# A change to a kernel

A Trainium2 kernel in Tile for eight cores. Each change is traced through the code before it is run; then its result is given, and at the end why.

## The inputs

From the reference program:

~~~python
kernel_name = 'mk_adj_preln_d2_adj_r2_aa0d4d'
~~~

The reference program's inputs, by name, type and shape, before any split over the cores:

~~~text
x: bfloat16 [128, 128, 384]
adj: bfloat16 [128, 128, 128]
L0_gnn_W_left: bfloat16 [2, 384, 384]
L0_gnn_W_right: bfloat16 [2, 384, 384]
L0_gnn_W_lin: bfloat16 [2, 384, 384]
L0_gnn_b_lin: bfloat16 [2, 384]
L0_gnn_ln_a: bfloat16 [2, 384]
L0_gnn_ln_b: bfloat16 [2, 384]
L1_gnn_W_left: bfloat16 [384, 384]
L1_gnn_b_left: bfloat16 [384]
L1_gnn_W_self: bfloat16 [384, 384]
L1_gnn_b_self: bfloat16 [384]
L1_gnn_W_right: bfloat16 [384, 384]
L1_gnn_b_right: bfloat16 [384]
L1_gnn_gamma: bfloat16 [384]
L1_gnn_beta: bfloat16 [384]
~~~

## The kernel

This version passes the check below.

~~~python
from bisect import insort
import numpy as np
import concourse.bass as bass
import concourse.tile as tile
from concourse import mybir
from concourse.libnrt import PhysicalAddress, get_dma_mask_from_physical, logical_to_physical_core_id
BF = mybir.dt.bfloat16
F32 = mybir.dt.float32
AF = mybir.ActivationFunctionType
OP = mybir.AluOpType
AX = mybir.AxisListType
NP = 8
S = 128
H = 384
HX = 386
TEMPER = float(np.sqrt(H))
ORDER = """A0a A0t A1a A1t A0n A0v A0c A2a A2t B0a B0t A1n A1v A3a A3t A1c A2n A2v B0n B0v A2c B1a B1t B1n
B1v A3n A3v A4a A4t B0c B1c C0a C0t A4n A4v A6a A6t C0n C0v A4c C0c B2a B2t A5a A5t A5n A5v A5c
A3c B5a B5t B3a B3t C1a C1t C1n C1v A6n A6v A6c A7a A7t B2n B2v B6a B6t C1c B2c B4a B4t B3n B3v
C2a C2t B5n B5v B5c B3c A7n A7v C3a C3t A7c B6n B6v C2n C2v B7a B7t B6c B4n B4v B4c C3n C3v B7n
B7v C2c C5a C5t C3c C6a C6t B7c C5n C5v C6n C6v C7a C7t C7n C7v C7c C4a C4t C6c C4n C4v C5c C4c""".split()
TAGS = {
    "mm": ("psum", 4), "pu": ("psum", 2), "pt": ("psum", 2), "px": ("psum", 4),
    "st": ("sbuf", 3), "mv": ("sbuf", 3), "r0": ("sbuf", 3), "xn": ("sbuf", 3),
    "adT": ("sbuf", 8), "cm": ("sbuf", 4), "c2": ("sbuf", 2), "am": ("sbuf", 2),
    "hT": ("sbuf", 4), "nT": ("sbuf", 6), "us": ("sbuf", 2), "e": ("sbuf", 3), "a3": ("sbuf", 2),
    "hl": ("sbuf", 3), "hx": ("sbuf", 4), "s": ("sbuf", 3), "q": ("sbuf", 3), "ss": ("sbuf", 3), "sg": ("sbuf", 3), "jk": ("sbuf", 1),
    "zs": ("sbuf", 3), "x2": ("sbuf", 4), "t": ("sbuf", 4), "xb": ("sbuf", 1), "o": ("sbuf", 5),
    "ns": ("sbuf", 2), "mx": ("sbuf", 2), "dm": ("sbuf", 2), "cs": ("sbuf", 2), "nm": ("sbuf", 2), "bs": ("sbuf", 2),
}
ENGINES = ("PE", "DVE", "ACT", "Pool", "NONE", "OUT")
class Buf:
    def __init__(self, tag, shape, dtype, ready=0.0):
        self.tag, self.shape, self.dtype, self.ready = tag, shape, dtype, ready
        self.writers, self.readers = [], []
        self.number = None
        self.tile = None
    def __getitem__(self, key):
        return self.tile[key]
class Task:
    def __init__(self, eng, cost, fn, r, w, prio):
        self.eng, self.cost, self.fn, self.r, self.w, self.prio = eng, cost, fn, r, w, prio
        self.key = self.options = None
        self.deps = set()
        self.end = None
class Graph:
    def __init__(self):
        self.tasks = []
        self.prio = 0.0
    def choose(self, key, options, fn, r=(), w=()):
        eng, cost = options[MODES.get(key, 0)]
        t = self.add(eng, cost, lambda: fn(eng), r, w)
        t.key, t.options = key, options
        return t
    def add(self, eng, cost, fn, r=(), w=()):
        t = Task(eng, cost, fn, list(r), list(w), self.prio)
        for b in r:
            t.deps.update(b.writers)
            if b in w:
                t.deps.update(b.readers)
        for b in r:
            b.readers.append(t)
        for b in w:
            b.writers.append(t)
        t.deps.discard(t)
        t.seq = len(self.tasks)
        self.tasks.append(t)
        return t
    def schedule(self, tags):
        tasks = self.tasks
        ready = {eng: [] for eng in ENGINES}
        free = {eng: 0.0 for eng in ENGINES}
        for t in tasks:
            t.left = len(t.deps)
            t.when = max([b.ready for b in t.r], default=0.0)
            t.next = []
            for b in {*t.r, *t.w}:
                b.left = getattr(b, "left", 0) + 1
                b.ends = {}
        for t in tasks:
            for d in t.deps:
                d.next.append(t)
        for t in tasks:
            if not t.left:
                insort(ready[t.eng], (t.prio, t.seq, t))
        olds = {tag: [] for tag in tags}
        banks = [None] * 8
        live = {}
        done = []
        def released(b, eng):
            w = 0.0
            for e, end in b.ends.items():
                if e != eng and e != "NONE" and eng != "NONE":
                    end += 200.0
                if end > w:
                    w = end
            return w
        def bank_for(eng):
            best, at = None, 0.0
            for i, old in enumerate(banks):
                if old is None:
                    return i, 0.0
                if old.left:
                    continue
                w = released(old, eng)
                if best is None or w < at:
                    best, at = i, w
            return best, at
        def earliest(t):
            when = t.when
            for b in t.w:
                if b.tag is None or b.number is not None:
                    continue
                pool, n = tags[b.tag]
                if pool == "psum":
                    if live.get(b.tag, 0) >= n:
                        return None
                    bank, at = bank_for(t.eng)
                    if bank is None:
                        return None
                else:
                    if len(olds[b.tag]) < n:
                        continue
                    old = olds[b.tag][-n]
                    if old.left:
                        return None
                    at = released(old, t.eng)
                if at > when:
                    when = at
            return when
        while len(done) < len(tasks):
            start, item = None, None
            for eng, items in ready.items():
                f = free[eng]
                if start is not None and f >= start:
                    continue
                for n, it in enumerate(items):
                    if it[2].when >= (start if start is not None else 1e18):
                        continue
                    e = earliest(it[2])
                    if e is None:
                        continue
                    if e < f:
                        e = f
                    if start is None or e < start:
                        start, item = e, it
                    if e <= f:
                        break
            if item is None:
                return None, float("inf")
            t = item[2]
            eng = t.eng
            t.start, t.end = start, start + t.cost
            free[eng] = t.end
            ready[eng].remove(item)
            for b in t.w:
                if b.tag is not None and b.number is None:
                    b.number = len(olds[b.tag])
                    olds[b.tag].append(b)
                    if tags[b.tag][0] == "psum":
                        b.bank, _ = bank_for(eng)
                        banks[b.bank] = b
                        live[b.tag] = live.get(b.tag, 0) + 1
            for b in {*t.r, *t.w}:
                b.left -= 1
                b.ends[eng] = max(t.end, b.ends.get(eng, 0.0))
                if not b.left and b.tag is not None and tags[b.tag][0] == "psum":
                    live[b.tag] -= 1
            for n in t.next:
                lat = latency(eng, n.eng)
                if t.end + lat > n.when:
                    n.when = t.end + lat
                n.left -= 1
                if not n.left:
                    insort(ready[n.eng], (n.prio, n.seq, n))
            done.append(t)
        return done, max(t.end for t in done)
def latency(a, b):
    if "NONE" in (a, b):
        return 0.0
    if a == b:
        return 0.0 if a == "PE" else 130.0
    return 5000.0 if b == "OUT" else 200.0
def mm_cost(n, k=1):
    return k * (n / 1.95 + 2.5)
def act_cost(n, aps=0):
    return 0.714 * n + 125 + 70 * aps
def build(order, K):
    g = Graph()
    nc = K.nc
    pos = {item: float(i) for i, item in enumerate(order)}
    wt = [Buf(None, None, None) for _ in range(5)]
    blb = [Buf(None, None, None) for _ in range(2)]
    bxb = [Buf(None, None, None) for _ in range(3)]
    a0fb = Buf(None, None, None)
    def centre(dst, b, ready):
        raw = Buf(None, None, None, ready)
        def f(s):
            sm = s[:]
            nc.vector.tensor_reduce(out=sm, in_=b(), op=OP.add, axis=AX.X)
            nc.vector.tensor_scalar(out=sm, in0=sm, scalar1=-1.0 / H, scalar2=None, op0=OP.mult)
            nc.vector.tensor_scalar(out=b(), in0=b(), scalar1=sm, scalar2=None, op0=OP.add)
        s = Buf("bs", [128, 1], F32)
        g.add("DVE", 1000, lambda: f(s), r=[raw], w=[s, dst])
    def prep(i):
        raw = Buf(None, None, None, K.ready[f"wn{i}"])
        for c in range(3):
            pt, ns, nm = Buf("mm", [128, 3, 129], F32), Buf("ns", [128, 1], F32), Buf("nm", [128, 1], F32)
            def tr(c=c, pt=pt):
                for k in range(3):
                    nc.tensor.matmul(pt[:, k], lhsT=K.wn(i)[:, k, c * 128:(c + 1) * 128], rhs=K.iden1[:],
                                     start=(k == 0), stop=(k == 2), skip_group_check=True)
            g.add("PE", mm_cost(129, 3), tr, r=[raw], w=[pt])
            g.add("DVE", 70, lambda pt=pt, ns=ns: nc.vector.tensor_reduce(
                out=ns[:], in_=pt[:, :, 128], op=OP.add, axis=AX.X), r=[pt], w=[ns])
            g.add("DVE", 70, lambda ns=ns, nm=nm: nc.vector.tensor_scalar(
                out=nm[:], in0=ns[:], scalar1=1.0 / H, scalar2=None, op0=OP.mult), r=[ns], w=[nm])
            def ev(eng, c=c, pt=pt, nm=nm):
                dst = K.wt[i][:, c].rearrange("p (k o) -> p k o", k=3)
                if eng == "DVE":
                    nc.vector.tensor_scalar(out=dst, in0=pt[:, :, 0:128], scalar1=nm[:], scalar2=None, op0=OP.add)
                else:
                    nc.scalar.activation(dst, pt[:, :, 0:128], AF.Identity, bias=nm[:], scale=1.0)
            g.choose(("W", i, c, 0), [("ACT", 470), ("DVE", 469)], ev, r=[pt, nm], w=[wt[i]])
    def rstd(dst, src, srcbuf, eps, scale, power, b=slice(0, 2), epsbuf=None):
        def f():
            nc.scalar.activation(dst[:, b], src(), AF.Ln, bias=eps(), scale=scale)
            nc.scalar.activation(dst[:, b], dst[:, b], AF.Exp, scale=power)
        g.add("ACT", 350, f, r=[srcbuf] + ([epsbuf] if epsbuf else []), w=[dst])
    def ln_rows(src, srcbuf, pool=False):
        st, mv, r = Buf("st", [128, 2, 6], F32), Buf("mv", [128, 2, 2], F32), Buf("r0", [128, 2], F32)
        xn = Buf("xn", [128, 2, H], BF)
        def stats():
            for b in range(2):
                nc.vector.bn_stats(out=st[:, b], in_=src()[:, b])
            for b in range(2):
                nc.vector.bn_aggr(out=mv[:, b], in_=st[:, b])
        g.add("DVE", 1150, stats, r=[srcbuf], w=[st, mv])
        rstd(r, lambda: mv[:, :, 1], mv, lambda: K.eps5[:], 1.0, -0.5)
        def norm():
            for b in range(2):
                (nc.gpsimd if pool else nc.vector).tensor_scalar(
                    out=xn[:, b], in0=src()[:, b], scalar1=mv[:, b, 0:1],
                    scalar2=r[:, b:b + 1], op0=OP.subtract, op1=OP.mult)
        g.add("Pool" if pool else "DVE", 860 if pool else 580, norm, r=[srcbuf, mv, r], w=[xn])
        return xn
    def transposed(xn, P, ph):
        at(P, ph + "t")
        pt = Buf("pt", [128, 3, 2, 128], BF)
        def f():
            for b in range(2):
                for c in range(3):
                    nc.tensor.transpose(pt[:, c, b], xn[:, b, c * 128:(c + 1) * 128], K.ident[:])
        g.add("PE", mm_cost(128, 6), f, r=[xn], w=[pt])
        return pt
    def relu_T(xn, P, ph):
        pt = transposed(xn, P, ph)
        hT = Buf("hT", [128, 3, 2, 128], BF)
        def f(eng):
            if eng == "ACT":
                nc.scalar.activation(hT[:], pt[:], AF.Relu)
            else:
                nc.vector.tensor_scalar(out=hT[:], in0=pt[:], scalar1=0.0, scalar2=None, op0=OP.max)
        g.choose(("H", "AC".index(ph), P.p, 0), [("ACT", act_cost(768)), ("DVE", 865)], f, r=[pt], w=[hT])
        return hT
    class Pair:
        pass
    pairs = []
    for p in range(NP):
        P = Pair()
        P.p = p
        P.x = Buf(None, None, None, K.ready[f"x{p}"])
        P.a = Buf(None, None, None, K.ready[f"a{p}"])
        pairs.append(P)
    def at(P, part):
        g.prio = pos[f"{part[0]}{P.p}{part[1]}"]
    def masks(P):
        p = P.p
        pt = Buf("pt", [128, 2, 128], BF)
        P.adT = adT = Buf("adT", [128, 2, 128], BF)
        P.cm = cm = Buf("cm", [128, 2, 128], BF)
        c2 = Buf("c2", [128, 2, 128], BF)
        P.am = am = Buf("am", [128, 2, 3, 128], BF)
        at = lambda: K.at(p)
        def tr():
            for b in range(2):
                nc.tensor.transpose(pt[:, b], at()[:, b], K.ident[:])
        g.add("PE", mm_cost(128, 2), tr, r=[P.a], w=[pt])
        def copy(eng):
            nc.scalar.copy(adT[:], pt[:]) if eng == "ACT" else nc.vector.tensor_copy(adT[:], pt[:])
        g.choose(("T", p, 0, 0), [("ACT", act_cost(256)), ("DVE", 335)], copy, r=[pt], w=[adT])
        g.add("Pool", 350, lambda: nc.gpsimd.affine_select(
            out=c2[:], in_=at(), compare_op=OP.is_gt, fill=0.0,
            base=0, pattern=[[0, 2], [1, 128]], channel_multiplier=-1), r=[P.a], w=[c2])
        g.add("Pool", 350, lambda: nc.gpsimd.affine_select(
            out=cm[:], in_=adT[:], compare_op=OP.is_ge, fill=0.0,
            base=0, pattern=[[0, 2], [-1, 128]], channel_multiplier=1), r=[adT], w=[cm])
        g.choose(("M", p, 0, 0), [("Pool", 590), ("DVE", 202)], lambda eng: K.on(eng).tensor_tensor(
            out=cm[:], in0=cm[:], in1=c2[:], op=OP.add), r=[cm, c2], w=[cm])
    def masks_C(P):
        adT, am = P.adT, P.am
        def f():
            for k, op in ((0, OP.is_gt), (1, OP.is_equal)):
                nc.gpsimd.affine_select(out=am[:, :, k], in_=adT[:], compare_op=op, fill=0.0,
                                        base=0, pattern=[[0, 2], [-1, 128]], channel_multiplier=1)
            nc.gpsimd.affine_select(out=am[:, :, 2], in_=adT[:], compare_op=OP.is_gt, fill=0.0,
                                    base=0, pattern=[[0, 2], [1, 128]], channel_multiplier=-1)
        g.add("Pool", 1050, f, r=[adT], w=[am])
    def value_rows(key, hT, b, i, bias, biasbuf, dst, dstbuf):
        mode = MODES.get(key, 0)
        ps = Buf("mm", [128, H], F32)
        def f(eng):
            if mode == 1:
                nc.tensor.matmul(ps[:], lhsT=K.ones[0:1, :], rhs=bias()[0:1, :], start=True, stop=False)
            for k in range(3):
                nc.tensor.matmul(ps[:], lhsT=hT[:, k, b], rhs=K.wt[i][:, k], start=(k == 0 and mode != 1), stop=(k == 2))
        g.choose(key, [("PE", mm_cost(H, n)) for n in (3, 4, 3)], f, r=[hT, wt[i], biasbuf], w=[ps])
        moved = Buf(None, None, None)
        def move(eng):
            if mode:
                nc.scalar.copy(dst(), ps[:])
            else:
                nc.vector.tensor_tensor(out=dst(), in0=ps[:], in1=bias(), op=OP.add)
        g.choose(key, [("DVE", 469), ("ACT", act_cost(H)), ("ACT", act_cost(H))], move, r=[ps], w=[dstbuf, moved])
        def add(eng):
            if mode == 2:
                nc.gpsimd.tensor_tensor(out=dst(), in0=dst(), in1=bias(), op=OP.add)
        g.choose(key, [("NONE", 0), ("NONE", 0), ("Pool", 864)], add, r=[moved], w=[dstbuf])
    def attention_L0(P, l, hT):
        at(P, "AB"[l] + "n")
        wraw = [Buf(None, None, None, K.ready[f"wl{l}"]), Buf(None, None, None, K.ready[f"wr{l}"])]
        nT = [Buf("nT", [128, 2, 2, 128], BF) for _ in range(3)]
        for c in range(3):
            ps = Buf("mm", [128, 2, 2, 128], F32)
            def f(c=c, ps=ps):
                for side, w in enumerate((K.wl[l], K.wr[l])):
                    for k in range(3):
                        nc.tensor.matmul(ps[:, side], lhsT=w[:, k, c * 128:(c + 1) * 128],
                                         rhs=hT[:, k], start=(k == 0), stop=(k == 2))
            g.add("PE", mm_cost(256, 6), f, r=[hT, *wraw], w=[ps])
            g.choose(("N" + "AB"[l], P.p, c, 0), [("ACT", 478), ("DVE", 602)], lambda eng, c=c, ps=ps: (
                nc.scalar.copy if eng == "ACT" else nc.vector.tensor_copy)(nT[c][:], ps[:]), r=[ps], w=[nT[c]])
        hl = Buf("hl", [128, 2, HX], BF)
        g.add("Pool", 40, lambda: nc.gpsimd.memset(hl[:, :, H:HX], 1.0), w=[hl])
        at(P, "AB"[l] + "v")
        for b in range(2):
            value_rows(("AB"[l], P.p, b, 0), hT, b, l, lambda: K.bl[l], blb[l], lambda b=b: hl[:, b, 0:H], hl)
        at(P, "AB"[l] + "n")
        pu = Buf("pu", [128, 2, 2, 128], F32)
        for c in range(3):
            def scores(c=c):
                for b in range(2):
                    nc.tensor.matmul(pu[:, b], lhsT=hT[:, c, b], rhs=nT[c][:, :, b], start=(b == 0 and c == 0),
                                     stop=(c == 2), skip_group_check=True)
            g.add("PE", mm_cost(256, 2), scores, r=[hT, nT[c]], w=[pu])
        us = Buf("us", [128, 2, 128], F32)
        e = Buf("e", [128, 2, 128], BF)
        g.add("DVE", 335, lambda: nc.vector.copy_predicated(pu[:, :, 0], K.m8[:], pu[:, :, 1]), r=[pu], w=[pu])
        g.add("DVE", 335, lambda: nc.vector.tensor_tensor(out=us[:], in0=pu[:, :, 0], in1=P.cm[:], op=OP.mult),
              r=[pu, P.cm], w=[us])
        g.add("ACT", act_cost(256), lambda: nc.scalar.activation(e[:], us[:], AF.Exp, scale=1.0 / TEMPER), r=[us], w=[e])
        g.choose(("E" + "AB"[l], P.p, 0, 0), [("DVE", 202), ("Pool", 590)], lambda eng: K.on(eng).tensor_tensor(
            out=e[:], in0=e[:], in1=P.adT[:], op=OP.mult), r=[e, P.adT], w=[e])
        return e, hl
    def squares(px, q, ss, b):
        jk = Buf("jk", [128, H], BF)
        g.add("ACT", act_cost(H, q is not None) + 93, lambda: nc.scalar.activation(
            jk[:], px[:, 0:H], AF.Square, scale=q[:, b:b + 1] if q else 1.0, accum_out=ss[:, b:b + 1]),
            r=[px] + ([q] if q else []), w=[ss, jk])
    def ctx_L0(P, l, e, hl):
        at(P, "AB"[l] + "c")
        px = [Buf("px", [128, 512], F32) for _ in range(2)]
        s, q, sg = Buf("s", [128, 2], F32), Buf("q", [128, 2], F32), Buf("sg", [128, 2], F32)
        for b in range(2):
            g.add("PE", mm_cost(H + 1, 1), lambda b=b: nc.tensor.matmul(
                px[b][:, 0:H + 1], lhsT=e[:, b], rhs=hl[:, b, 0:H + 1], start=True, stop=True), r=[e, hl], w=[px[b]])
            g.add("DVE", 70, lambda b=b: nc.vector.tensor_scalar(
                out=s[:, b:b + 1], in0=px[b][:, H:H + 1], scalar1=1e-10, scalar2=None, op0=OP.add), r=[px[b]], w=[s])
        g.add("DVE", 80, lambda: nc.vector.reciprocal(q[:], s[:]), r=[s], w=[q])
        ss = Buf("ss", [128, 2], F32)
        for b in range(2):
            squares(px[b], q, ss, b)
        rstd(sg, lambda: ss[:], ss, lambda: K.tiny[:], 1.0 / (H - 1), 0.5)
        g.add("DVE", 70, lambda: nc.vector.scalar_tensor_tensor(out=sg[:], in0=sg[:], scalar=1e-3, in1=s[:],
                                                                op0=OP.add, op1=OP.mult), r=[sg, s], w=[sg])
        g.add("DVE", 80, lambda: nc.vector.reciprocal(sg[:], sg[:]), r=[sg], w=[sg])
        return px, sg
    def affine_relu_add(p, px, sg, ab, a, bb, bv, res, resbuf, o, b, key, last=None):
        t = Buf("t", [128, H], BF)
        g.add("DVE", 529, lambda: nc.vector.scalar_tensor_tensor(
            out=t[:], in0=px[:, 0:H], scalar=sg[:, b:b + 1], in1=a(), op0=OP.mult, op1=OP.mult),
            r=[px, sg, ab], w=[t])
        if last:
            g.add("DVE", 270, lambda: nc.vector.tensor_tensor(out=t[:], in0=t[:], in1=last[:, b], op=OP.add),
                  r=[t, last], w=[t])
            g.add("DVE", 270, lambda: nc.vector.tensor_tensor(out=o[:, b], in0=t[:], in1=res()[:, b], op=OP.max),
                  r=[t, resbuf], w=[o])
            return
        both = [("Pool", 864), ("DVE", 270)]
        g.choose((key + "1", p, b, 0), both, lambda eng: K.on(eng).tensor_tensor(
            out=t[:], in0=t[:], in1=bv(), op=OP.add), r=[t, bb], w=[t])
        def relu(eng):
            if eng == "DVE":
                nc.vector.tensor_scalar(out=t[:], in0=t[:], scalar1=0.0, scalar2=None, op0=OP.max)
            else:
                nc.scalar.activation(t[:], t[:], AF.Relu)
        g.choose((key + "2", p, b, 0), [("DVE", 169), ("ACT", act_cost(H))], relu, r=[t], w=[t])
        g.choose((key + "3", p, b, 0), both, lambda eng: K.on(eng).tensor_tensor(
            out=o[:, b], in0=t[:], in1=res()[:, b], op=OP.add), r=[t, resbuf], w=[o])
    def const(name):
        return Buf(None, None, None, K.ready[name])
    def phase_A(P):
        p = P.p
        xn = ln_rows(lambda: K.xt(p), P.x)
        masks(P)
        hT = relu_T(xn, P, "A")
        e, hl = attention_L0(P, 0, hT)
        px, sg = ctx_L0(P, 0, e, hl)
        P.zs = zs = Buf("zs", [128, 2, H], BF)
        for b in range(2):
            def f(eng, b=b):
                if eng == "ACT":
                    nc.scalar.activation(zs[:, b], px[b][:, 0:H], AF.Copy, scale=sg[:, b:b + 1])
                else:
                    nc.vector.tensor_scalar(out=zs[:, b], in0=px[b][:, 0:H], scalar1=sg[:, b:b + 1], scalar2=None,
                                            op0=OP.mult)
            g.choose(("Z", p, b, 0), [("ACT", act_cost(H, 1)), ("DVE", 469)], f, r=[px[b], sg], w=[zs])
    def phase_B(P):
        p = P.p
        pt = transposed(P.zs, P, "B")
        hT = Buf("hT", [128, 3, 2, 128], BF)
        def f():
            for c in range(3):
                nc.scalar.activation(hT[:, c], pt[:, c], AF.Relu, bias=K.b0f[:, c:c + 1], scale=K.a0f[:, c:c + 1])
        g.add("ACT", 3 * act_cost(256, 2), f, r=[pt, a0fb], w=[hT])
        e, hl = attention_L0(P, 1, hT)
        px, sg = ctx_L0(P, 1, e, hl)
        P.x2 = Buf("x2", [128, 2, H], BF)
        for b in range(2):
            affine_relu_add(p, px[b], sg, const("va1"), lambda: K.a1, const("b1"), lambda: K.b1, lambda: K.xt(p), P.x, P.x2, b, "RB")
    def phase_C(P):
        p = P.p
        xn = ln_rows(lambda: P.x2, P.x2)
        masks_C(P)
        hT = relu_T(xn, P, "C")
        xb = None
        if p >= QUICK:
            xb = Buf("xb", [128, 2, H], BF)
            g.add("Pool", 1650, lambda: nc.gpsimd.tensor_tensor(
                out=xb[:], in0=P.x2[:], in1=K.bet.unsqueeze(1).to_broadcast([128, 2, H]), op=OP.add),
                r=[P.x2, const("bet")], w=[xb])
        at(P, "Cn")
        pu = Buf("pu", [128, 2, 128], F32)
        def scores():
            for b in range(2):
                for c in range(3):
                    nc.tensor.matmul(pu[:, b], lhsT=hT[:, c, b], rhs=hT[:, c, b],
                                     start=(b == 0 and c == 0), stop=(c == 2), skip_group_check=True)
        g.add("PE", mm_cost(128, 6), scores, r=[hT], w=[pu])
        mx, dm = Buf("mx", [128, 2], F32), Buf("dm", [128, 2, 128], BF)
        g.add("DVE", 335, lambda: nc.vector.tensor_reduce(out=mx[:], in_=pu[:], op=OP.max, axis=AX.X), r=[pu], w=[mx])
        def diag():
            for b in range(2):
                nc.vector.tensor_scalar(out=dm[:, b], in0=K.ident[:], scalar1=mx[:, b:b + 1], scalar2=None, op0=OP.mult)
        g.add("DVE", 220, diag, r=[mx], w=[dm])
        g.add("PE", mm_cost(256), lambda: nc.tensor.matmul(pu[:], lhsT=K.nones[:], rhs=dm[:], start=False, stop=True,
                                                           skip_group_check=True), r=[pu, dm], w=[pu])
        e, a3 = Buf("e", [128, 2, 128], BF), Buf("a3", [128, 2, 3, 128], BF)
        g.add("ACT", act_cost(256), lambda: nc.scalar.activation(e[:], pu[:], AF.Exp, scale=1.0 / TEMPER), r=[pu], w=[e])
        for b in range(2):
            g.choose(("X", p, b, 0), [("DVE", 270), ("Pool", 864)], lambda eng, b=b: K.on(eng).tensor_tensor(
                out=a3[:, b], in0=e[:, b].unsqueeze(1).to_broadcast([128, 3, 128]), in1=P.am[:, b], op=OP.mult),
                r=[e, P.am], w=[a3])
        fine = p >= FINE
        px = [Buf("px", [128, 512], F32) for _ in range(2)]
        hxs = [Buf("hx", [128, 3, HX], BF) for _ in range(2)]
        for b in range(2):
            hx = hxs[b]
            at(P, "Cv")
            g.add("Pool", 40, lambda hx=hx: nc.gpsimd.memset(hx[:, :, H:HX], 1.0), w=[hx])
            for k3 in range(3):
                value_rows(("C", p, b, k3), hT, b, 2 + k3, lambda k3=k3: K.bx[k3], bxb[k3],
                           lambda hx=hx, k3=k3: hx[:, k3, 0:H], hx)
            at(P, "Cc")
            def ctx(b=b, hx=hx):
                for k3 in range(3):
                    nc.tensor.matmul(px[b][:, 0:H + 1], lhsT=a3[:, b, k3], rhs=hx[:, k3, 0:H + 1],
                                     start=(k3 == 0), stop=(k3 == 2))
                nc.tensor.matmul(px[b][:, H + 1:H + 2], lhsT=e[:, b], rhs=K.onec[:, 0:1], start=True, stop=True)
            g.add("PE", mm_cost(H + 1, 3) + 10, ctx, r=[a3, hx, e], w=[px[b]])
        at(P, "Cc")
        o = Buf("o", [128, 2, H], BF)
        q, ss, sg = Buf("q", [128, 2], F32), Buf("ss", [128, 2], F32), Buf("sg", [128, 2], F32)
        for bs in ((slice(0, 1), slice(1, 2)) if fine else (slice(0, 2),)):
            cs = Buf("cs", [128, 2, 2], F32)
            if fine:
                q, ss, sg = Buf("q", [128, 2], F32), Buf("ss", [128, 2], F32), Buf("sg", [128, 2], F32)
            def tail(bs, cs, q, ss, sg):
                for b in range(bs.start, bs.stop):
                    g.add("DVE", 70, lambda b=b: nc.vector.tensor_copy(cs[:, b], px[b][:, H:H + 2]), r=[px[b]], w=[cs])
                for b in range(bs.start, bs.stop):
                    squares(px[b], None, ss, b)
                g.add("DVE", 70, lambda: nc.vector.scalar_tensor_tensor(
                    out=q[:, bs], in0=cs[:, bs, 1], scalar=1e-10, in1=cs[:, bs, 0], op0=OP.mult, op1=OP.add),
                    r=[cs], w=[q])
                g.add("DVE", 70, lambda: nc.vector.scalar_tensor_tensor(
                    out=q[:, bs], in0=q[:, bs], scalar=1e-12, in1=q[:, bs], op0=OP.mult, op1=OP.mult), r=[q], w=[q])
                if fine:
                    rstd(sg, lambda: ss[:, bs], ss, lambda: q[:, bs], 1.0 / H, -0.5, bs, q)
                else:
                    g.add("DVE", 70, lambda: nc.vector.scalar_tensor_tensor(
                        out=ss[:, bs], in0=ss[:, bs], scalar=1.0 / H, in1=q[:, bs], op0=OP.mult, op1=OP.add),
                        r=[ss, q], w=[ss])
                    rstd(sg, lambda: ss[:, bs], ss, lambda: 0.0, 1.0, -0.5, bs)
                for b in range(bs.start, bs.stop):
                    affine_relu_add(p, px[b], sg, const("gam"), lambda: K.gam, const("bet"), lambda: K.bet,
                                    lambda: P.x2, P.x2, o, b, "RC", xb)
                sent = Buf(None, None, None)
                g.add("Pool", 400, lambda: K.send(p, o, bs), r=[o], w=[sent])
                g.add("OUT", 2190 * (bs.stop - bs.start), lambda: None, r=[sent, o])
            tail(bs, cs, q, ss, sg)
    phases = {"A": phase_A, "B": phase_B, "C": phase_C}
    g.prio = pos["A0a"] + 0.5
    prep(0)
    prep(1)
    centre(blb[0], lambda: K.bl[0], K.ready["bl"])
    g.prio = pos["B0a"] - 0.5
    raw = Buf(None, None, None, K.ready["a0c"])
    g.add("DVE", 150, lambda: K.columns(), r=[raw], w=[a0fb])
    centre(blb[1], lambda: K.bl[1], K.ready["bl"])
    g.prio = pos["C0a"] - 2.5
    for i in range(3):
        prep(2 + i)
        centre(bxb[i], lambda i=i: K.bx[i], K.ready["bx"])
    for p in range(NP):
        for ph in "ABC":
            at(pairs[p], ph + "a")
            phases[ph](pairs[p])
    return g
READY = {"x0": 2600, "wn0": 3500, "a0": 3900, "wn1": 4750, "wl0": 5650, "wr0": 6550, "x1": 7100, "a1": 7500,
         "bl": 8100, "a0c": 8400, "x2": 9600, "x3": 9600, "wl1": 12700, "wr1": 13600, "va1": 13900, "b1": 14200,
         "wn2": 15100, "wn3": 16000, "wn4": 16900, "bx": 18000, "gam": 18300, "bet": 18600,
         "x4": 20800, "x5": 20800, "x6": 20800, "x7": 20800,
         "a2": 11800, "a3": 11800, "a4": 11800, "a5": 11800, "a6": 11800, "a7": 11800}
FINE = 4
QUICK = 5
MODES = {('C', 0, 0, 0): 2, ('C', 0, 1, 0): 2, ('C', 0, 1, 1): 2, ('C', 0, 1, 2): 2, ('C', 1, 0, 1): 2, ('C', 1, 1, 1): 2, ('C', 2, 0, 1): 2, ('C', 2, 0, 2): 1, ('C', 2, 1, 0): 1, ('C', 2, 1, 1): 2, ('C', 3, 0, 0): 1, ('C', 3, 1, 2): 1, ('C', 4, 0, 0): 2, ('C', 4, 0, 1): 1, ('C', 4, 0, 2): 1, ('C', 4, 1, 0): 1, ('C', 4, 1, 1): 2, ('C', 4, 1, 2): 1, ('C', 5, 0, 0): 2, ('C', 5, 0, 2): 2, ('C', 5, 1, 0): 1, ('C', 5, 1, 1): 2, ('C', 6, 0, 1): 2, ('C', 6, 1, 0): 1, ('C', 7, 0, 2): 2, ('C', 7, 1, 0): 1, ('C', 7, 1, 1): 1}
class Consts:
    nc = eps5 = tiny = None
    def on(self, eng):
        return self.nc.vector if eng == "DVE" else self.nc.gpsimd
    ready = READY
def input_shard_spec():
    c = ("core_a", "core_b", "hbm")
    return {"x": (c, None, None), "adj": (c, None, None)}
def kernel(tc, ins, outs):
    nc = tc.nc
    out = outs[0]
    x, adj = ins["x"], ins["adj"]
    groups = [list(range(8))]
    nc.scalar.preload_act_table_set("natural_log_exp_and_others")
    with tc.sbuf_pool(name="const", bufs=1) as cp, \
         tc.sbuf_pool(name="work", bufs=1) as wp, \
         tc.psum_pool(name="ps", bufs=1) as pp:
        K = Consts()
        K.nc = nc
        ev = [cp.tile([128, 7, 2, H], BF, name=f"ev{p}", tag=f"ev{p}") for p in range(NP)]
        xts, ats = {}, {}
        def load_x(lo, hi):
            t = cp.tile([128, 2 * (hi - lo), H], BF, name=f"x{lo}", tag=f"x{lo}")
            nc.sync.dma_start(out=t[:], in_=x[2 * lo:2 * hi].rearrange("b s h -> s b h"))
            for p in range(lo, hi):
                xts[p] = t[:, 2 * (p - lo):2 * (p - lo) + 2]
        def load_a(lo, hi):
            t = cp.tile([128, 2 * (hi - lo), S], BF, name=f"adj{lo}", tag=f"adj{lo}")
            nc.sync.dma_start(out=t[:], in_=adj[2 * lo:2 * hi].rearrange("b s h -> s b h"))
            for p in range(lo, hi):
                ats[p] = t[:, 2 * (p - lo):2 * (p - lo) + 2]
        def load_w(nm, ap, tag=None):
            t = cp.tile([128, 3, H], BF, name=nm, tag=tag or nm, bufs=3 if tag else 1)
            nc.sync.dma_start(out=t[:], in_=ap.rearrange("(k p) h -> p k h", p=128))
            return t
        def bc(name, ap, n=1):
            t = cp.tile([128, n * H], BF, name=name, tag=name)
            nc.sync.dma_start(out=t[:], in_=ap.partition_broadcast(128))
            return t
        wl, wr, wn = [None] * 2, [None] * 2, [None] * 5
        load_x(0, 1)
        wn[0] = load_w("wn0", ins["L0_gnn_W_lin"][0], "wraw")
        load_a(0, 1)
        wn[1] = load_w("wn1", ins["L0_gnn_W_lin"][1], "wraw")
        wl[0] = load_w("wl0", ins["L0_gnn_W_left"][0])
        wr[0] = load_w("wr0", ins["L0_gnn_W_right"][0])
        load_x(1, 2)
        load_a(1, 2)
        blt = bc("bl", ins["L0_gnn_b_lin"].rearrange("l h -> (l h)"), 2)
        a0c = cp.tile([128, 3], BF, name="a0c")
        b0c = cp.tile([128, 3], BF, name="b0c")
        nc.sync.dma_start(out=a0c[:], in_=ins["L0_gnn_ln_a"][0].rearrange("(c p) -> p c", p=128),
                          allow_slow_non_contiguous=True)
        nc.sync.dma_start(out=b0c[:], in_=ins["L0_gnn_ln_b"][0].rearrange("(c p) -> p c", p=128),
                          allow_slow_non_contiguous=True)
        load_x(2, 4)
        load_a(2, 8)
        wl[1] = load_w("wl1", ins["L0_gnn_W_left"][1])
        wr[1] = load_w("wr1", ins["L0_gnn_W_right"][1])
        a1 = bc("a1", ins["L0_gnn_ln_a"][1])
        b1 = bc("b1", ins["L0_gnn_ln_b"][1])
        for i, nm in enumerate(("L1_gnn_W_left", "L1_gnn_W_self", "L1_gnn_W_right")):
            wn[2 + i] = load_w(nm, ins[nm], "wraw")
        bx = [bc(f"bx{i}", ins[n][:]) for i, n in
              enumerate(("L1_gnn_b_left", "L1_gnn_b_self", "L1_gnn_b_right"))]
        gam = bc("gam", ins["L1_gnn_gamma"][:])
        bet = bc("bet", ins["L1_gnn_beta"][:])
        load_x(4, 8)
        K.xt, K.at = (lambda p: xts[p]), (lambda p: ats[p])
        K.wl, K.wr, K.wn = wl, wr, (lambda i: wn[i])
        K.bl = [blt[:, 0:H], blt[:, H:2 * H]]
        K.a1, K.b1, K.bx, K.gam, K.bet = a1[:], b1[:], [b[:] for b in bx], gam[:], bet[:]
        K.iden1 = cp.tile([128, 129], BF, name="iden1")
        K.ident = ident = K.iden1[:, 0:128]
        nc.gpsimd.memset(ident[:], 0.0)
        nc.gpsimd.affine_select(out=ident[:], in_=ident[:], compare_op=OP.not_equal, fill=1.0,
                                base=0, pattern=[[-1, 128]], channel_multiplier=1)
        nc.gpsimd.memset(K.iden1[:, 128:129], -1.0)
        K.onec = cp.tile([128, 2], BF, name="onec")
        nc.gpsimd.memset(K.onec[:], 1.0)
        K.m8 = cp.tile([128, 2, 128], mybir.dt.int8, name="m8")
        onesw = cp.tile([128, 2, 128], BF, name="onesw")
        nc.gpsimd.memset(onesw[:], 1.0)
        K.ones = onesw[:, 0]
        nc.gpsimd.affine_select(out=K.m8[:], in_=onesw[:], compare_op=OP.is_gt, fill=0.0,
                                base=0, pattern=[[0, 2], [1, 128]], channel_multiplier=-1)
        K.nones = cp.tile([128, 128], BF, name="nones")
        nc.gpsimd.memset(K.nones[:], -1.0)
        K.eps5, K.tiny = (cp.tile([128, 1], F32, name=n) for n in ("eps5", "tiny"))
        for t, v in ((K.eps5, 1e-5), (K.tiny, 1e-18)):
            nc.gpsimd.memset(t[:], v)
        K.a0f = cp.tile([128, 3], F32, name="a0f")
        K.b0f = cp.tile([128, 3], F32, name="b0f")
        K.wt = [cp.tile([128, 3, H], BF, name=f"wt{i}", tag=f"wt{i}") for i in range(5)]
        zeros = cp.tile([128, 256], BF, name="zeros")
        nc.vector.memset(zeros[:], 0.0)
        cold = pp.tile([128, 256], F32, name="cold", tag="bank7", bufs=1)
        for _ in range(16):
            nc.tensor.matmul(cold[:], lhsT=zeros[:, 0:128], rhs=zeros[:], start=True, stop=True)
        def columns():
            nc.vector.tensor_copy(K.a0f[:], a0c[:])
            nc.vector.tensor_copy(K.b0f[:], b0c[:])
        K.columns = columns
        incs = [sum(get_dma_mask_from_physical(logical_to_physical_core_id(r, node),
                                               logical_to_physical_core_id(0, node)).bit_count()
                    for r in range(1, 8)) for node in range(4)]
        ov = out.rearrange("(r q t) s h -> q s r t h", r=8, q=NP)
        entered = []
        def send(p, o, bs):
            land = cc.sems[p + max(0, p - FINE) + bs.start]
            for arm in tc.SwitchCoreId([mybir.EngineType.Pool, mybir.EngineType.SP], n=512):
                node = arm.node_id_4
                rank = arm.logical % 8
                if rank == 0:
                    if not entered or entered[0] == p:
                        entered[:] = [p]
                        cc.wait_entry_barrier(synchronizes=[ev[p][:]])
                    cc.wait_inc(land, incs[node], acquire=[ev[p][:, :, bs]])
                    nc.sync.dma_start(out=ov[p][:, 0, bs], in_=o[:, bs])
                    for b in range(bs.start, bs.stop):
                        nc.sync.dma_start(out=ov[p][:, 1:8, b], in_=ev[p][:, :, b])
                else:
                    me = int(arm) % 128
                    to = logical_to_physical_core_id(arm.logical - rank, node)
                    pa = PhysicalAddress.from_phys(to, node_id=node)
                    cc.remote_dma(ev[p][:, rank - 1, bs], o[:, bs], remote_sem=land, pid=pa.pnc,
                                  routing_id=pa.rid, dma_engine_mask=get_dma_mask_from_physical(me, to))
        K.send = send
        g = build(ORDER, K)
        tasks, _ = g.schedule(TAGS)
        count = {}
        with tc.collective(replica_groups=groups, shared_outs=[e[:] for e in ev], sems=2 * NP - FINE) as cc, tc.manual_schedule():
            for t in tasks:
                for b in t.w:
                    if b.tag is not None and b.tile is None:
                        pool, n = TAGS[b.tag]
                        count[b.tag] = count.get(b.tag, 0) + 1
                        name = f"{b.tag}_{count[b.tag]}"
                        if pool == "psum":
                            b.tile = pp.tile(b.shape, b.dtype, name=name, tag=f"bank{b.bank}", bufs=1)
                        else:
                            b.tile = wp.tile(b.shape, b.dtype, name=name, tag=b.tag, bufs=n)
                t.fn()
~~~

## The check

Each version is built for the chip and then run in the instruction-level simulator with its race detector on. The run must end, and the outputs must be finite and agree with the reference within bounds. A version can fail by a data race, a semaphore race, a deadlock, NaN or inf, wrong values, a read of memory that it has not written, or a refusal by the build. The simulator fills memory that was never written with NaN and refuses most reads of bytes that still belong to an earlier tile. Tile gives a tile its slot at its first write; tiles of one tag take their slots in the order in which the code first writes them, while other ready work may be reordered; a deadlock over slots is found when the kernel is built.

## Change 1, to the kernel above

~~~diff
--- before.py
+++ after.py
@@ -14,13 +14,12 @@
 H = 384
 HX = 386
 TEMPER = float(np.sqrt(H))
-ORDER = """A0a A0t A1a A1t A0n A0v A0c A2a A2t B0a B0t A1n A1v A3a A3t A1c A2n A2v B0n B0v A2c B1a B1t B1n
-B1v A3n A3v A4a A4t B0c B1c C0a C0t A4n A4v A6a A6t C0n C0v A4c C0c B2a B2t A5a A5t A5n A5v A5c
-A3c B5a B5t B3a B3t C1a C1t C1n C1v A6n A6v A6c A7a A7t B2n B2v B6a B6t C1c B2c B4a B4t B3n B3v
-C2a C2t B5n B5v B5c B3c A7n A7v C3a C3t A7c B6n B6v C2n C2v B7a B7t B6c B4n B4v B4c C3n C3v B7n
-B7v C2c C5a C5t C3c C6a C6t B7c C5n C5v C6n C6v C7a C7t C7n C7v C7c C4a C4t C6c C4n C4v C5c C4c""".split()
+ORDER = """A1a A0a A1t A0t A1v A0n A0v A0c A2a A1n A2t A2v A2n A1c B0a B1a B1t B0t A3a A3t A4a B0n B0v A2c A3v B1v A4t A3n B1n B0c
+C0a A3c A6a B2a A5a A6t A4v A5t A4n A6v B1c A5v C0t A6n A4c C0n B3a A6c B2t B2n C0v A5n C1a C1t B2v A7a C1n C0c A7t B3t
+B3v A5c B4a B4t C1v B2c A7v B5a B3n B6a B5t C1c B3c B5v B5n A7n B5c A7c C2a B6t C2t B6n C3a C2n B4n B6v B7a C3t C3n B6c
+B4v C6a B7t C6t C5a C2v C5t C2c B4c C3v B7n B7v C5n C3c B7c C6n C5v C5c C7a C4a C7t C4t C6v C4n C7n C6c C7v C4v C7c C4c""".split()
 TAGS = {
-    "mm": ("psum", 4), "pu": ("psum", 2), "pt": ("psum", 2), "px": ("psum", 4),
+    "mm": ("psum", 5), "pu": ("psum", 2), "pt": ("psum", 2), "px": ("psum", 4),
     "st": ("sbuf", 3), "mv": ("sbuf", 3), "r0": ("sbuf", 3), "xn": ("sbuf", 3),
     "adT": ("sbuf", 8), "cm": ("sbuf", 4), "c2": ("sbuf", 2), "am": ("sbuf", 2),
     "hT": ("sbuf", 4), "nT": ("sbuf", 6), "us": ("sbuf", 2), "e": ("sbuf", 3), "a3": ("sbuf", 2),
@@ -543,8 +542,22 @@
          "x4": 20800, "x5": 20800, "x6": 20800, "x7": 20800,
          "a2": 11800, "a3": 11800, "a4": 11800, "a5": 11800, "a6": 11800, "a7": 11800}
 FINE = 4
-QUICK = 5
-MODES = {('C', 0, 0, 0): 2, ('C', 0, 1, 0): 2, ('C', 0, 1, 1): 2, ('C', 0, 1, 2): 2, ('C', 1, 0, 1): 2, ('C', 1, 1, 1): 2, ('C', 2, 0, 1): 2, ('C', 2, 0, 2): 1, ('C', 2, 1, 0): 1, ('C', 2, 1, 1): 2, ('C', 3, 0, 0): 1, ('C', 3, 1, 2): 1, ('C', 4, 0, 0): 2, ('C', 4, 0, 1): 1, ('C', 4, 0, 2): 1, ('C', 4, 1, 0): 1, ('C', 4, 1, 1): 2, ('C', 4, 1, 2): 1, ('C', 5, 0, 0): 2, ('C', 5, 0, 2): 2, ('C', 5, 1, 0): 1, ('C', 5, 1, 1): 2, ('C', 6, 0, 1): 2, ('C', 6, 1, 0): 1, ('C', 7, 0, 2): 2, ('C', 7, 1, 0): 1, ('C', 7, 1, 1): 1}
+QUICK = 6
+MODES = {(k[0], *map(int, k[1:4])): int(k[4]) for k in (i.split(":") for i in """W:0:2:0:1 W:1:0:0:1 W:2:1:0:1 W:4:2:0:1 T:0:0:0:1 M:0:0:0:1 NA:0:1:0:1 A:0:0:0:2 EA:0:0:0:1 NB:0:0:0:1
+NB:0:2:0:1 EB:0:0:0:1 RB3:0:0:0:1 X:0:1:0:1 C:0:0:0:2 C:0:0:2:2 C:0:1:0:2 RC3:0:0:0:1 RC1:0:1:0:1 RC3:0:1:0:1
+M:1:0:0:1 NA:1:2:0:1 A:1:0:0:2 Z:1:0:0:1 Z:1:1:0:1 B:1:1:0:2 EB:1:0:0:1 RB2:1:1:0:1 RB3:1:1:0:1 H:1:1:0:1
+X:1:1:0:1 C:1:1:0:2 C:1:1:2:2 RC2:1:0:0:1 RC3:1:0:0:1 NA:2:1:0:1 A:2:1:0:2 EA:2:0:0:1 Z:2:0:0:1 NB:2:0:0:1
+NB:2:1:0:1 B:2:0:0:2 B:2:1:0:2 EB:2:0:0:1 RB3:2:0:0:1 RB1:2:1:0:1 RB2:2:1:0:1 H:1:2:0:1 X:2:0:0:1 C:2:0:0:2
+C:2:1:1:2 RC2:2:0:0:1 RC1:2:1:0:1 RC2:2:1:0:1 T:3:0:0:1 H:0:3:0:1 NA:3:0:0:1 A:3:0:0:2 EA:3:0:0:1 Z:3:1:0:1
+NB:3:0:0:1 NB:3:1:0:1 B:3:0:0:2 EB:3:0:0:1 RB2:3:0:0:1 X:3:0:0:1 C:3:0:2:2 C:3:1:0:2 C:3:1:2:2 RC3:3:0:0:1
+RC2:3:1:0:1 RC3:3:1:0:1 T:4:0:0:1 NA:4:1:0:1 A:4:0:0:2 NB:4:1:0:1 B:4:1:0:2 EB:4:0:0:1 RB1:4:0:0:1 RB3:4:0:0:1
+RB1:4:1:0:1 RB2:4:1:0:1 X:4:1:0:1 C:4:0:0:1 C:4:0:1:2 C:4:0:2:2 C:4:1:0:1 C:4:1:1:1 C:4:1:2:1 RC1:4:0:0:1
+RC2:4:0:0:1 RC3:4:0:0:1 RC1:4:1:0:1 RC2:4:1:0:1 RC3:4:1:0:1 M:5:0:0:1 NA:5:0:0:1 NA:5:1:0:1 NA:5:2:0:1
+A:5:1:0:2 EA:5:0:0:1 Z:5:0:0:1 Z:5:1:0:1 NB:5:0:0:1 EB:5:0:0:1 RB3:5:0:0:1 RB2:5:1:0:1 C:5:0:0:2 C:5:0:2:2
+C:5:1:0:1 RC2:5:0:0:1 RC3:5:0:0:1 RC1:5:1:0:1 RC2:5:1:0:1 RC3:5:1:0:1 H:0:6:0:1 NA:6:0:0:1 A:6:1:0:2
+EA:6:0:0:1 Z:6:0:0:1 NB:6:1:0:1 B:6:0:0:2 EB:6:0:0:1 RB1:6:0:0:1 RB2:6:0:0:1 RB1:6:1:0:1 RB2:6:1:0:1 C:6:0:0:1
+C:6:0:1:2 C:6:0:2:1 C:6:1:1:1 C:6:1:2:2 T:7:0:0:1 M:7:0:0:1 H:0:7:0:1 NA:7:1:0:1 A:7:0:0:2 Z:7:1:0:1
+NB:7:0:0:1 B:7:0:0:2 B:7:1:0:2 RB1:7:0:0:1 RB2:7:0:0:1 RB3:7:0:0:1 C:7:0:0:2 C:7:0:1:1 C:7:0:2:1 C:7:1:2:2""".split())}
 class Consts:
     nc = eps5 = tiny = None
     def on(self, eng):
~~~

### Trace

1. The hunks in order.
 - `ORDER`: a new permutation; it sets `pos`, hence `g.prio`, hence the code order that `schedule` emits.
 - `TAGS["mm"]`: 4 becomes 5, a live limit on PSUM buffers of tag `mm`.
 - `QUICK`: 5 becomes 6; pair 5 loses `xb` and takes the three-step tail of `affine_relu_add`.
 - `MODES`: parsed from a string; now sets W, T, M, H, NA/NB, EA/EB, Z, X, RB1-3, RC1-3, A and B keys besides C.

2. `ORDER` completeness. `at` does `pos[f"{part[0]}{P.p}{part[1]}"]` and needs 3 phases x 8 pairs x 5 parts (a, t, n, v, c) = 120 names. The four lines hold 30 names each. Pair 0: A0a A0t A0n A0v A0c, B0a B0t B0n B0v B0c, C0a C0t C0n C0v C0c are all there. Pair 4: A4a A4t A4v A4n A4c, B4a B4t B4n B4v B4c, C4a C4t C4v C4n C4c. Pair 7: A7a A7t A7v A7n A7c, B7a B7t B7n B7v B7c, C7a C7t C7n C7v C7c. No KeyError follows. `pos["A0a"] + 0.5` is now 1.5.

3. Parsing. `"W:0:2:0:1"` splits to five fields; the key is `("W", 0, 2, 0)` and the value 1. `choose` looks up `("W", i, c, 0)`, the same form. `H:1:1:0` matches `("H", "AC".index(ph), P.p, 0)` with ph C, pair 1. Mode 2 occurs only under A, B and C, whose option lists have three entries; the rest have value 1 with two entries. No index overruns.

4. Are the newly chosen engines legal? Pool options newly reached: `EA/EB` (`e`, `adT`), `X` (`e` broadcast, `P.am`, out `a3`), and, under the A and B keys, the mode-2 add of `value_rows` (`dst()`, `bias()`); all are SBUF work or const tiles. The Trainium skill (PSUM) forbids GpSimd any PSUM operand; none has one. DVE newly reads PSUM in T (`pt`), H (`pt`), NA/NB (`ps`), Z (`px`) and W (`pt` with pointer scalar `nm`), each with one PSUM tensor input and an SBUF output, which that page permits. `M` on DVE takes `cm`, `c2` in SBUF, both from partition 0. RB2/RC2 on ACT runs `AF.Relu` in place in SBUF; `relu_T` already uses Relu under the preloaded set, and the skill's ScalarE page puts relu in every set. Legal throughout.

5. Closures. `choose` wraps `lambda: fn(eng)`. `ev` binds `c`, `pt`, `nm` by default; the N lambda binds `c=c, ps=ps`; X binds `b=b`; Z's `f(eng, b=b)`. In `affine_relu_add` the names `t`, `b` are locals of one call. Nothing binds late to a wrong buffer.

6. Could mode 2 for A and B let the context matmul run between the ACT copy and the Pool add? `move` has `w=[dstbuf, moved]`; `add` has `r=[moved], w=[dstbuf]`; `ctx_L0` is added later with `r=[e, hl]`, so its `deps` take every writer of `hl`, the memset and both adds included. Code order is copy, add, matmul, and Tile places the waits from it. The bias is centred first: `f` reads `biasbuf`, and `move` follows `f` through `ps`. Closed.

7. A1v now precedes A1n, while the memset of `hl[:, :, H:HX]` has priority An. Could the ones column be read unwritten? The memset is a writer of `hl`, so the matmul over `hl[:, b, 0:H + 1]` depends on it at any priority. The same holds for `hx`.

8. Other chains free of priority: `wt[i]` gets its writers in `prep`, called before the phase loop, and `value_rows` reads `wt[i]`; `a0fb` is written by `columns` before phase B reads it; `zs` is read by `transposed` with both halves as writers. In `masks`, M has `cm` in r and w, so it follows the select; the `us` product follows M. In phase C the accumulate `r=[pu, dm], w=[pu]` waits for readers and writers of `pu`, so the max is taken first, and `e` follows.

9. `mm` at 5. The limits sum to 5+2+2+4 = 13 against 8 banks, but tiles use `tag=f"bank{b.bank}"` with `bufs=1`, and `bank_for` skips a bank whose `old.left` is nonzero. A bank is handed on only after every access of the old buffer is in `done`. No two tiles overlap and no space grows: eight tags of at most 2 KiB. Each group's start still opens its own bank: `pu` and `prep` start once and overwrite cleared columns, and `ctx` opens column H+1 after its main group has stopped.

10. SBUF slots: `earliest` demands `olds[b.tag][-n].left == 0`, so the nth previous tile's accesses all precede the first write in code order. Tile then sees a total order in which each slot's users are behind; no cycle arises. SBUF counts are unchanged.

11. Could the greedy loop itself stall and return `None`? For example `t` (4) and `x2` (4): B4's tiles wait on C2, B7's on C3, and C2, C3 also need `t`. In the list, C2c stands before B4c and C3c before B7c; B5c and B6c come after C0c and C1c. The priorities favour the release, though start times decide; a full hand simulation is out of reach. `return None, float("inf")` would make `for t in tasks` fail at build. This stays as residual risk, and the list is consistent with the slot counts.

12. Load queue. `wraw` has 3 slots: wn3 reuses wn0's, wn4 wn1's; `bx`, `gam`, `bet`, `load_x(4, 8)` come after them in the code. A cycle needs an instruction that waits for wn3 or wn4 ahead of `prep(0)`/`prep(1)` on an engine. wn3 and wn4 have `ready` 16000 and 16900, the instructions of pairs 4 to 7 20800, and `prep` 3500 and 4750 at priority 1.5, so preps come first by time although A4a and A6a moved.

13. `QUICK`: for p=5 `xb` is `None`, so `if last` is false and t gets `+bet`, `relu`, `+x2`. This equals max(t + x2 + bet, x2), the other form. `xb` keeps users 6 and 7 in its one slot, and its class truth is unaffected.

14. Sends. `land` indices: pairs 0-3 give 0-3, pair 4 gives 4, 5, pair 7 gives 10, 11, of 12 sems. C0c comes long before any fine pair, so `entered` should hold a pair with a single send and the entry barrier be met once per arm. Distinct semaphores make completion order between pairs irrelevant. All cores trace one order.

15. Numbers: mode 2 adds one bf16 rounding before the bias in A and B, as C already does under bounds that held. It is small relative to the layer norm that follows.

16. Weighing: no fault is certain. The riskiest new access is the Pool add into `hl` after the ACT copy, closed by `r=[moved], w=[dstbuf]` with the matmul's `deps.update(b.writers)`. The remaining risk is a stall of the greedy schedule. A pass is forecast.

Verdict before the run: it passes the check (chance of passing: 91 in 100).

### Result

The version read memory that it had not written, or went out of bounds.

~~~text
concourse.bass_interp.WorkerFailure: Worker process crashed during simulation: 3 (exit code 1), 6 (exit code 1), 7 (exit code 1)
Worker 3 raised RuntimeError: Attempt to read data for psum tensor pu_14_2608 (id: 156) accessed memory that's potentially conflicting with
- px_23_2484 (line 700, id: 145)
(The other workers' errors are in this exception's `raised`, and on stderr.)
~~~

## Trying a fix

Worker 3 reports a read of `pu_14_2608` on bytes still held by `px_23_2484`. Here a PSUM read before a write is a matmul with `start=False`, since every other task that reads a `pu` has it in `r` and follows its writers. Phase C puts its scores in one task, starting first, so `pu_14` is an `attention_L0` tile. There `g.add` gives three tasks `w=[pu]` without `pu` in `r`: no edge orders them. Each waits only for `hT` and its `nT[c]`. The new NA/NB entries in `MODES` split those copies between ACT and DVE, so a later `c` can be scheduled first, likely here, while `start=(b == 0 and c == 0)` stays with task 0. It then accumulates on the old bank, and task 0 later clears its bits. The repair must open the bank in whichever task is emitted first. An edge between tasks would do, but would alter the schedule. All other groups sit in one task.

~~~diff
--- before.py
+++ after.py
@@ -347,9 +347,12 @@
         at(P, "AB"[l] + "n")
         pu = Buf("pu", [128, 2, 2, 128], F32)
+        issued = []
         for c in range(3):
             def scores(c=c):
+                issued.append(c)
                 for b in range(2):
-                    nc.tensor.matmul(pu[:, b], lhsT=hT[:, c, b], rhs=nT[c][:, :, b], start=(b == 0 and c == 0),
-                                     stop=(c == 2), skip_group_check=True)
+                    nc.tensor.matmul(pu[:, b], lhsT=hT[:, c, b], rhs=nT[c][:, :, b],
+                                     start=(b == 0 and len(issued) == 1),
+                                     stop=(len(issued) == 3), skip_group_check=True)
             g.add("PE", mm_cost(256, 2), scores, r=[hT, nT[c]], w=[pu])
         us = Buf("us", [128, 2, 128], F32)
~~~

`t.fn()` runs in emitted order, so the first `scores` of each `pu` starts the bank and the third stops it, whatever `c` it carries. The `b == 1` half then finds clear bits and overwrites, as before. The sum over three chunks does not depend on their order beyond fp32 rounding. Tasks, costs, edges, slots and banks are unchanged, so the greedy schedule that already built stays. What remains is a second fault hidden by the crash, in the sends or in values. Chance of passing: 91 in 100.

The patched version passed the check.

The run confirms that opening each layer-0 `pu` in its first emitted `scores` cures the fault in the simulator; the patched version was not run on a chip. The patch adds no edge and gives up neither an overlap nor a part of the change. One sentence is false: "All other groups sit in one task." The phase C `pu` group spans two, `scores` and the `K.nones` matmul, which `r=[pu, dm]` orders, so nothing there needs mending.

## Why change 1 failed

`Graph.add` runs `deps.update(b.writers)` over `r` alone, so tasks that only write one buffer have no order among themselves. `schedule` may emit them by readiness. In the kernel before the change `MODES` held only C keys, so all N copies sat on ACT, in c order, and the start came first.

The PSUM page of the Trainium skill settles that a chip is harmed: without `first_mm` stale data is added where a bit is set, and the later `first_mm` clears the bits and overwrites, losing the earlier partial sum, with no error.

The trace in hindsight. Step 9 is where the trace went wrong: "Each group's start still opens its own bank: `pu` and `prep` start once and overwrite cleared columns". It assumed that the task holding the start is emitted first. For `prep` that holds, since its three matmuls sit in one task. Step 8 checked only the phase C `pu`, and passed over `attention_L0`. Step 4 saw that NA and NB now put copies on DVE but asked only whether the operand was legal. Step 12 is too broad where it gives the instructions of pairs 4 to 7 `ready` 20800: their mask tasks that read `P.a` have 11800. Its conclusion stands, since that is still later than the 3500 and 4750 of the preps, and `load_a(2, 8)` is queued before wn3.

Reading `g.add("PE", mm_cost(256, 2), scores, r=[hT, nT[c]], w=[pu])` beside `add` would have shown the missing edge. A key such as `NA:3:0:0:1`, which puts the c=0 copy on DVE (602) and leaves c=1 on ACT (478), shows how the order can be reversed; the message does not settle which entry did it here. Step 11's residual risk, a stalled greedy schedule, did not occur: a program was built and simulated, and the patched version, with its tasks and edges unchanged, passed.

To carry over. When a change moves the producers of an accumulation group's operands to different engines, check that the matmul with `start` is still issued before the group's others, by a declared dependency or by choosing it at issue, and that the order did not merely follow from one engine's queue.
